# A change to a kernel

A Trainium2 kernel in raw Bass. Each change is traced through the code before it is run; then its result is given, and at the end why.

## The inputs

From the reference program:

~~~python
kernel_name = 'mk_gps_d1_gnn_r16_5ec06f'
~~~

The reference program's inputs, by name, type and shape:

~~~text
x: float32 [625, 768]
src: int32 [20625]
dst: int32 [20625]
edge_weight1: float32 [20625, 1]
L0_gnn_W_ah: float32 [768, 768]
L0_gnn_b_ah: float32 [768]
L0_gnn_W0: float32 [768, 768]
L0_gnn_a_src0: float32 [4, 192]
L0_gnn_a_dst0: float32 [4, 192]
L0_gnn_b0: float32 [768]
L0_gnn_W1: float32 [768, 768]
L0_gnn_a_src1: float32 [4, 192]
L0_gnn_a_dst1: float32 [4, 192]
L0_gnn_b1: float32 [768]
L0_gnn_W2: float32 [768, 768]
L0_gnn_a_src2: float32 [4, 192]
L0_gnn_a_dst2: float32 [4, 192]
L0_gnn_b2: float32 [768]
L0_gnn_W_out: float32 [2304, 768]
L0_gnn_b_out: float32 [768]
L0_mix_w_qkv: float32 [768, 2304]
L0_mix_w_proj: float32 [768, 768]
L0_mix_b_proj: float32 [768]
L0_ffn_W1_w: float32 [768, 2304]
L0_ffn_W1_b: float32 [2304]
L0_ffn_W2_w: float32 [768, 768]
L0_ffn_W2_b: float32 [768]
L0_ffn_r_w: float32 [768, 8]
L0_ffn_r_b: float32 [8]
L0_ffn_fc_w: float32 [8, 768, 3072]
L0_ffn_fc_b: float32 [8, 3072]
L0_ffn_proj_w: float32 [8, 3072, 768]
L0_ffn_proj_b: float32 [8, 768]
L0_ffn_ln1_w: float32 [768]
L0_ffn_ln1_b: float32 [768]
L0_ffn_ln2_w: float32 [768]
L0_ffn_ln2_b: float32 [768]
~~~

## The kernel

This version passes the check below. Parts that the changes do not touch are left out, as marked.

~~~python
from contextlib import ExitStack
import concourse.bass as bass
from concourse import mybir
ALU = mybir.AluOpType
ACT = mybir.ActivationFunctionType
F32, F32R, F16, BF16, I32, U32 = (mybir.dt.float32, mybir.dt.float32r, mybir.dt.float16, mybir.dt.bfloat16,
                                  mybir.dt.int32, mybir.dt.uint32)
AX_X = mybir.AxisListType.X
N, D, E = 625, 768, 20625
NT, TT = 5, 125
TP, HT = 626, 314
KC = D // 128
GH, GC = 4, 192
L = 3
NHD = L * GH
MH = 12
EP = (E + 255) // 256
NO_EDGE = 2000
HID, NE = 4 * D, 8
QC = HID // 2 // 128
RING, RAW = 6, 3
# ... lines 22 to 24 left out
PAIRS = 3
# ... lines 26 to 28 left out
class Psum:
    def __init__(self):
        self.at, self.last, self.when, self.uses, self.clock = {}, {}, [0] * 8, [0] * 8, 0
    def place(self, key, width, banks):
        ok = [b for b in banks if all(x in banks for x in range(b, b + width)) and (width == 1 or b % 2 == 0)]
        home = min(ok, key=lambda b: (max(self.when[b:b + width]), b))
        self.clock += 1
        before = []
        for b in range(home, home + width):
            self.when[b] = self.clock
            if b in self.last and self.last[b] not in before:
                before.append(self.last[b])
            self.last[b] = key
        self.at[key] = (home, self.uses[home], before)
        self.uses[home] += 1
def plan():
    steps, psum = [], Psum()
    slot = [0]
    banks = [0, 1, 2, 3, 6, 7]
    def f_step(name, *args):
        psum.place((name, *args), 2, banks)
        steps.append(("F", name, args, slot[0], (name, *args)))
        slot[0] += 1
# ... lines 52 to 56 left out
    def x_step(name, *args, width=2, where=None):
        psum.place((name, *args), width, where or banks)
        steps.append(("X", name, args, slot[0], (name, *args)))
# ... lines 60 to 68 stand in the diff
        for c in range(CHUNKS):
            todo.append(("chunk", j, c))
# ... lines 71 to 85 left out
    for fo in range(KC):
# ... lines 87 to 99 left out
        if psum.last[b] not in before_sums:
            before_sums.append(psum.last[b])
        psum.last[b] = "heads"
    banks = [0, 1, 2, 3, 7]
# ... lines 104 to 145 left out
    banks = [0, 1, 2, 3, 4, 5, 6, 7]
# ... lines 147 to 153 left out
    for u in range(2):
        for g in range(2):
# ... lines 156 to 161 stand in the diff
    x_step("wT")
    for hp in range(MH // 2):
        if hp >= 2 and hp + 1 < KC:
            f_step("v", hp + 1)
# ... lines 166 to 177 stand in the diff
MOE_USES = [PSUM.uses[2 * p] for p in range(3)]
AGG_AT = [i for i, s in enumerate(STEPS) if s[1] == "agg"]
# ... lines 180 to 196 left out
def gnn_block(nc, a, out):
# ... lines 198 to 204 left out
    def at(name, shape, dt, off):
        size = 2 if dt in (F16, BF16) else 4
        n = size
        for s in shape[1:]:
            n *= s
        assert off % 32 == 0 and base + off + n <= top, (name, off, n)
        return nc.alloc_sbuf_tensor_at(name, shape, dt, offset=base + off)
# ... lines 212 to 219 left out
    f0_hi = at("f0_hi", [128, KC, TP], F32R, F0)
# ... lines 221 to 225 left out
    def small(name, shape, dt=F32):
        n = 4
        for s in shape[1:]:
            n *= s
        t = at(name, shape, dt, o[0])
        o[0] += (n + 31) // 32 * 32
        return t
    ident = small("ident", [128, 128])
    ones = small("ones", [128, 128])
    bias_row = small("bias_row", [60, 128])
    bias_col = small("bias_col", [128, 60])
    stats = small("stats", [128, 2 * KC, 6])
# ... lines 238 to 251 left out
    mix_r = small("mix_r", [128, 2])
    mix_t = small("mix_t", [128, 6])
# ... lines 254 to 256 left out
    gate_idx = small("gate_idx", [1, NE], U32)
    gate_col = small("gate_col", [128, 4])
    z_mv = small("z_mv", [128, KC, 2])
    y_mean = small("y_mean", [128, KC])
# ... lines 261 to 268 stand in the diff
    bsm = small("bsm", [5, 8])
    e_ends = small("e_ends", [EP, 2])
    row_t = small("row_t", [12, N])
    relu_t = small("relu_t", [128, 2, TP])
    B = o[0]
    def span(shape, dt=F32):
        n = 2 if dt in (F16, BF16) else 4
        for s in shape[1:]:
            n *= s
        return (n + 31) // 32 * 32
# ... lines 279 to 283 left out
    gacc = take("gacc", [125, NT, D])
# ... lines 285 to 294 left out
    q_fm = take("q_fm", [128, TP])
    k_fm = take("k_fm", [128, TP])
    t_fm = take("t_fm", [128, TP])
# ... lines 298 to 313 left out
    x_tm = take("x_tm", [125, NT, D])
# ... lines 315 to 327 left out
    z_fm = take("z_fm", [128, KC, TP])
# ... lines 329 to 333 left out
    pj_b = take("pj_b", [125, D])
# ... lines 335 to 340 stand in the diff
    o_tm = at("o_tm", [125, 2, D], F32, B)
    ctx = ExitStack()
    with ctx:
        ps = ctx.enter_context(nc.psum_tensor("ps", [128, 4096], F32))
        AGG = 2048
        MISC = 3584
        sem = lambda name: ctx.enter_context(nc.semaphore(name))
        filled = [sem(f"filled{i}") for i in range(8)]
        freed = [sem(f"freed{i}") for i in range(8)]
        w_landed = [sem(f"w_landed{i}") for i in range(RAW)]
        w_hi_ready, w_lo_ready = sem("w_hi_ready"), sem("w_lo_ready")
        ln_stats, ln_mv = sem("ln_stats"), sem("ln_mv")
        pads, e_col_set, chunk_tile, chunk_used = sem("pads"), sem("e_col_set"), sem("chunk_tile"), sem("chunk_used")
        x_loaded = [sem(f"x_loaded{t}") for t in range(NT)]
# ... lines 355 to 360 left out
        hi_first = sem("hi_first")
        relu_split = sem("relu_split")
        y_split = sem("y_split")
        edges_f, bounds_ready = sem("edges_f"), sem("bounds_ready")
# ... lines 365 to 368 left out
        hs_summed = sem("hs_summed")
        hs_stored = [sem(f"hs_stored{i}") for i in range(3)]
        row_stored = sem("row_stored")
# ... lines 372 to 374 left out
        gacc_set = sem("gacc_set")
# ... lines 376 to 384 left out
        o_stored = [sem("o_stored0"), sem("o_stored1")]
# ... lines 386 to 398 stand in the diff
        def halves(b, m=128):
            return ps[0:m, b + 2:b + 1024].rearrange("p (h c) -> p h c", h=2)[:, :, 0:HT - 1]
        def two(ap):
            return ap.rearrange("p (h c) -> p h c", h=2)
        def tsp(b, m=128):
            return ps[0:m, b + 12:b + 12 + N]
        def wait_filled(eng, key):
            p, u, _ = PSUM.at[key]
            eng.wait_ge(filled[p], u + 1)
        def wait_freed(eng, key):
            p, u, _ = PSUM.at[key]
            eng.wait_ge(freed[p], u + 1)
        class Chain:
            def __init__(self, eng, s):
                self.eng, self.s, self.n = eng, s, 0
            def link(self, ins):
                ins.then_inc(self.s, 1)
                self.n += 1
# ... lines 417 to 423 stand in the diff
                wait_filled(eng, last_reader[n - RING])
        def cols(w, c0, c):
# ... lines 426 to 434 left out
        def t_piece(name, args, i):
            g = args[-2]
            if name == "h":
                w, r0, c0 = a[f"L0_gnn_W{args[0]}"], 0, 0
            elif name == "wo":
                w, r0, c0 = a["L0_gnn_W_out"], D * args[0], 0
            elif name == "proj":
                w, r0, c0 = a["L0_mix_w_proj"], 0, 0
            else:
                w, r0, c0 = a["L0_ffn_W1_w"], 0, D * args[0]
# ... lines 445 to 451 stand in the diff
        assert len(pieces) == MOE0
        @block.sync
        def _(sp):
            for t in range(NT):
                for p0, p1 in ((0, 112), (112, 125)):
                    sp.dma_start(x_tm[p0:p1, t, :], a["x"][TT * t + p0:TT * t + p1, :]).then_inc(x_loaded[t], 16)
            for n, (src, c) in enumerate(pieces):
                if n >= RAW:
# ... lines 460 to 470 stand in the diff
                for src in srcs:
                    sp.wait_ge(w_lo_ready, n - RAW + 1)
                    sp.dma_start(w_raw[:, n % RAW, :].rearrange("p (k n) -> p k n", n=128), src).then_inc(w_landed[n % RAW], 16)
                    n += 1
            for t in range(NT):
                sp.wait_ge(freed[2 * (t % 3)], MOE_USES[t % 3] + 24 + t // 3 + 1)
# ... lines 477 to 481 left out
        def _(pool):
# ... lines 483 to 502 left out
            for t in (f0_hi, f0_lo, f1_hi, f1_lo):
                last = pool.memset(t[:, :, N:TP].bitcast(F32), 0.0)
# ... lines 505 to 527 left out
            def load_as_row(j):
                if j >= 2:
                    pool.wait_ge(head_maxed, NT * (j - 1))
                pool.dma_start(as_row[:, j % 2, :], as_scr[j:j + 1, :].to_broadcast([128, N])).then_inc(asrow_loaded[j % 2], 16)
# ... lines 532 to 538 left out
            def load_h(j):
                if j >= 2:
                    pool.wait_ge(p_used, NT * (j - 1))
                pool.dma_start(h_tm[:, j % 2], h_scr[j].rearrange("(t p) c -> p t c", p=TT)).then_inc(h_loaded[j % 2], 16)
            def mix_pow(f):
                wait_freed(pool, ("mix", f, 1))
                pool.tensor_tensor(mix_r[:, :], mix_sum[:, 1:4:2], neg_half[:, 0:2], ALU.pow).then_inc(mix_rr, 1)
# ... lines 546 to 549 left out
            def store_mz(layer):
                wait_freed(pool, ("mzT", layer))
                pool.dma_start(mz_scr[layer], row_t[0:2 * GH, :]).then_inc(row_stored, 16)
# ... lines 553 to 570 stand in the diff
            load_rows(0)
            load_rows(1)
            store_y(1)
            load_as_row(4)
# ... lines 575 to 580 stand in the diff
                for nxt in AS_ROW_AT.get(j, ()):
                    load_as_row(nxt)
# ... lines 583 to 595 left out
            pool.wait_ge(p_used, NT * NHD)
# ... lines 597 to 602 stand in the diff
            for t in range(NT):
                pool.tensor_tensor(xr[:, t, :], xr[:, t, :], pj_b[:, :], ALU.add).then_inc(xr_ready, 1)
# ... lines 605 to 613 left out
            for hp in range(MH // 2):
# ... lines 615 to 622 left out
                for p0, p1 in ((0, 112), (112, 125)):
# ... lines 624 to 636 stand in the diff
        def _(pe):
            def begin(key):
                home, _, before = PSUM.at[key]
                for k in before:
                    if k == "heads":
                        pe.wait_ge(agg_freed, NHD)
# ... lines 643 to 656 stand in the diff
            def t_product(b, n0, xh, xl, t):
# ... lines 658 to 668 left out
            def transposes(b, src, m=128):
                for t in range(NT):
                    ins = pe.transpose(ps[0:m, b + 12 + TT * t:b + 12 + TT * t + TT], src(t), ident[0:TT, 0:TT])
# ... lines 672 to 684 stand in the diff
                        pe.wait_ge(relu_split, KC)
                elif name == "wo":
                    if args[1:] == (0, 0):
                        pe.wait_ge(relu_split, KC * (args[0] + 2))
                elif args == (0, 0):
# ... lines 690 to 701 stand in the diff
                    t_product(b, n0, xh, xl, args[-1]).then_inc(filled[b // 512], 1)
# ... lines 703 to 734 left out
                elif name == "chunk":
# ... lines 736 to 747 left out
                    for i in range(2 * PAIRS):
                        o = 2 * PAIRS * (n % 2) + i
                        pe.wait_ge(chunk_tile, 2 * PAIRS * n + i + 1)
# ... lines 751 to 753 left out
                    ins.then_inc(chunk_used, 1)
# ... lines 755 to 764 stand in the diff
                                ins = pe.matmul(ps[0:TT, b + c0:b + c0 + w], oh2_d[:, s, 0:TT], oh2_s[:, s, c0:c0 + w],
# ... lines 766 to 810 left out
                elif name == "av":
# ... lines 812 to 817 left out
                    ins.then_inc(filled[b // 512], 1)
                elif name == "mT":
                    t, = args
# ... lines 821 to 826 stand in the diff
                                  ).then_inc(gl_sum, 1)
# ... lines 828 to 830 left out
                    ins.then_inc(gate_mm, 1)
# ... lines 832 to 840 stand in the diff
            def quarter(it):
                n0 = MOE0 + 24 * it
                for c in range(QC):
                    p = c % 3
                    pe.wait_ge(w_lo_ready, n0 + (c + 1))
                    pe.wait_ge(freed[2 * p], MOE_USES[p] + 6 * it + c // 3)
                    f_product(1024 * p, [c % RING], KC, f0_hi, f0_lo).then_inc(filled[2 * p], 1)
                for fo in range(KC):
# ... lines 849 to 851 left out
                    hidden = (lambda k: pe.wait_ge(g_lo, QC * it + (k + 4))) if fo == 0 else None
                    f_product(1024 * p, [(2 * fo) % RING, (2 * fo + 1) % RING], QC, hid_hi, hid_lo, wait_k=hidden
                              ).then_inc(filled[2 * p], 1)
            with pe.Fori(0, 4) as it:
                quarter(it)
            for i in range(2):
# ... lines 858 to 864 stand in the diff
                for c in range(KC):
                    ins = pe.transpose(ps[0:TT, 1024 * p + 128 * c:1024 * p + 128 * c + 128], z_fm[:, c, TT * t:TT * t + TT], ident[:, :])
                ins.then_inc(filled[2 * p], 1)
        @block.scalar
        def _(act):
# ... lines 870 to 893 left out
            def free(ins, key):
                ins.then_inc(freed[PSUM.at[key][0]], 1)
# ... lines 896 to 912 left out
            def normalize(n, src, dst):
                t = n % NT
                act.wait_ge(nmr_ready, n + 1)
                act.activation(dst[:, t, :], src[:, t, :], ACT.Identity, bias=neg_mr[0:TT, t:t + 1],
                               scale=rstd[0:TT, t:t + 1]).then_inc(ln_out, 1)
            def chunks_of(b):
                return ps[:, b + 12:b + 12 + TT * KC].rearrange("p (k n) -> p k n", k=KC)
            def relu_parts(hi, src, bias, key):
# ... lines 921 to 928 left out
                act.activation(hi, t, ACT.Copy).then_inc(hi_first, 1)
            relus = [0]
            hs = 0
# ... lines 932 to 944 stand in the diff
                    j, = args
# ... lines 946 to 962 left out
                elif name == "ah":
                    fo, = args
# ... lines 965 to 982 left out
                elif name == "mix":
                    f, part = args
# ... lines 985 to 996 left out
                elif name == "gT":
# ... lines 998 to 1002 left out
                    k0 = KC * (1 + layer) + k
# ... lines 1004 to 1015 left out
                elif name == "v":
                    fo, = args
# ... lines 1018 to 1025 left out
                elif name == "av":
                    hp, = args
                    wait_filled(act, job)
# ... lines 1029 to 1035 stand in the diff
                                       scale=ln_scale[:, k:k + 1]).then_inc(y_fm_ready, 1)
# ... lines 1037 to 1042 stand in the diff
                act.wait_ge(w_landed[k % RAW], 16 * (MOE0 // RAW + 1) + 128 * it + 16 * (k // RAW))
                act.wait_ge(*moe_reader(it, k - RING))
                act.activation(w_hi[:, k % RING, :], w_raw[:, k % RAW, :], ACT.Copy).then_inc(w_hi_ready, 1)
# ... lines 1046 to 1072 left out
                                split_hi(it, k)
            with act.Fori(0, 3) as it:
# ... lines 1075 to 1081 stand in the diff
        def _(dve):
            chain = Chain(dve, dve_done)
# ... lines 1084 to 1092 left out
            def free(ins, key):
                ins.then_inc(freed[PSUM.at[key][0]], 1)
            def ln_mr(n):
                t = n % NT
                dve.wait_ge(rstd_ready, n + 1)
                dve.scalar_tensor_tensor(out=neg_mr[0:TT, t:t + 1], in0=mv[0:TT, t, 0:1], scalar=-1.0, in1=rstd[0:TT, t:t + 1],
                                         op0=ALU.mult, op1=ALU.mult).then_inc(nmr_ready, 1)
            def ln_tile(n, src):
                t = n % NT
                for g in range(2):
                    ins = dve.bn_stats(stats[0:TT, 2 * t + g, :], src[:, t, 384 * g:384 * g + 384])
                ins.then_inc(ln_stats, 1)
                dve.wait_ge(ln_stats, n + 1)
                dve.bn_aggr(mv[0:TT, t, :], stats[0:TT, 2 * t:2 * t + 2, :]).then_inc(ln_mv, 1)
                dve.wait_ge(ln_mv, n + 1)
                dve.tensor_scalar(var_eps[0:TT, t:t + 1], mv[0:TT, t, 1:2], LN_EPS, None, ALU.add).then_inc(var_ready, 1)
            def chunk_stats(k):
                for g, (c0, c1) in enumerate(((0, 313), (313, N))):
                    ins = dve.bn_stats(stats[:, 2 * k + g, :], z_fm[:, k, c0:c1])
                return ins
            def global_stats(i):
                dve.bn_aggr(gl[:, 0:2], stats[:, :, :]).then_inc(gl_in, 1)
                dve.wait_ge(gl_sum, 2 * i + 1)
                chain.link(dve.tensor_scalar(gl[:, 3:4], ps[:, MISC:MISC + 1], -1.0 / 128, None, ALU.mult))
                chain.link(dve.tensor_tensor(gl[:, 6:7], gl[:, 0:1], gl[:, 3:4], ALU.add))
                dve.scalar_tensor_tensor(out=gl[:, 2:3], in0=gl[:, 6:7], scalar=gl[:, 6:7], in1=gl[:, 1:2],
                                         op0=ALU.mult, op1=ALU.add).then_inc(gl_in, 1)
                dve.wait_ge(gl_sum, 2 * i + 2)
                dve.tensor_scalar(gl[:, 4:5], ps[:, MISC + 1:MISC + 2], float(KC * N) / (N * D - 1), GLN_EPS, ALU.mult,
                                  ALU.add).then_inc(gl_var, 1)
                dve.wait_ge(gl_rstd, i + 1)
                w0 = 36 + 12 * i
                chain.link(dve.tensor_scalar(ln_scale[:, :], bias_col[:, w0:w0 + KC], gl[:, 5:6], None, ALU.mult))
                dve.scalar_tensor_tensor(out=ln_bias[:, :], in0=ln_scale[:, :], scalar=gl[:, 3:4],
                                         in1=bias_col[:, w0 + KC:w0 + 2 * KC], op0=ALU.mult, op1=ALU.add).then_inc(gl_ready, 1)
# ... lines 1128 to 1141 left out
            def head_max(j):
# ... lines 1143 to 1163 left out
            def relu_lo_part(lo, hi, n):
                dve.wait_ge(hi_first, hf[0] + 1)
                hf[0] += 1
# ... lines 1167 to 1177 stand in the diff
            def mask_of(j):
                wait_freed(dve, ("count", j))
                dve.tensor_scalar(mask[:, j, :], count_ds[0:TT, :], 0.0, NEG, ALU.is_equal, ALU.mult).then_inc(mask_ready, 1)
# ... lines 1181 to 1198 stand in the diff
                    wait_filled(dve, job)
# ... lines 1200 to 1210 stand in the diff
                    meets = e_lo5[:, 1, 0:EP]
# ... lines 1212 to 1217 left out
                    for i, (shift, op) in enumerate(((-128.0, ALU.min), (1.0, ALU.max))):
                        chain.link(dve.scalar_tensor_tensor(out=e_lo5[:, 2 + i, 0:EP], in0=iota_f[0:5, 0:EP], scalar=shift,
                                                            in1=meets, op0=ALU.add, op1=ALU.mult))
                        chain.link(dve.tensor_reduce(bsm[:, 2 + i:3 + i], e_lo5[:, 2 + i, 0:EP], AX_X, op))
                    chain.link(dve.tensor_scalar(bsm[:, 4:5], bsm[:, 2:3], 128.0, float(EP - 1), ALU.add, ALU.min))
# ... lines 1223 to 1242 stand in the diff
                    n = CHUNKS * args[0] + args[1] + 1
                    if n < CHUNKS * NT:
# ... lines 1245 to 1251 stand in the diff
                            e = bass.ds(start + q + SPAN, 1)
# ... lines 1253 to 1257 left out
                elif name in ("xnT", "xT", "mT"):
                    t, = args
                    if name == "xT" and t + 2 < NT:
                        ln_mr(NT + t + 2)
# ... lines 1262 to 1267 stand in the diff
                elif name == "gT":
# ... lines 1269 to 1271 left out
                elif name == "h":
# ... lines 1273 to 1287 left out
                    ins.then_inc(hs_summed, 1)
                elif name == "asT":
                    dve.wait_ge(hs_summed, 2 * NT * L)
                    dve.tensor_scalar(as02[:, :, :], asd[:, :, 0:NHD], 0.2, None, ALU.mult).then_inc(as_scaled, 1)
                elif name == "mix":
                    f, part = args
# ... lines 1294 to 1315 stand in the diff
                            dve.wait_ge(y_stored, 32 * f)
                        chain.link(dve.tensor_copy(y_hi[:, :], t_fm[:, :]))
                        dve.tensor_tensor(y_lo[:, :], t_fm[:, :], y_hi[:, :].bitcast(F32), ALU.subtract).then_inc(y_ready, 1)
# ... lines 1319 to 1356 left out
                elif name == "scores":
                    wait_filled(dve, job)
                    for s in range(2):
# ... lines 1360 to 1362 left out
                        ins = dve.tensor_tensor(w_t[r, :, r], v, sm[r, 0:KC].to_broadcast([64, KC, 64]), ALU.subtract)
# ... lines 1364 to 1367 left out
                    dve.tensor_tensor(e_blk[:, :, :], e_blk[:, :, :], sm[:, 2 * KC:3 * KC].to_broadcast([128, KC, 128]),
                                      ALU.mult).then_inc(eblk_ready, 1)
                    free(dve.memset(sm[:, 3 * KC:3 * KC + 1], 0.0), job)
                elif name == "wT":
# ... lines 1372 to 1394 stand in the diff
                    chain.link(dve.tensor_tensor(y_mean[:, :], z_mv[:, :, 0], ln_scale[:, :], ALU.mult))
                    dve.tensor_tensor(y_mean[:, :], y_mean[:, :], ln_bias[:, :], ALU.add).then_inc(gate_in, 1)
# ... lines 1397 to 1407 left out
                    dve.max_index(gate_idx[:, :], gr(24), gr(16)).then_inc(gate_ready, 1)
                    for k in range(2, KC):
                        split_y(k)
                    pump(MOE0, MOE0 + RING)
# ... lines 1412 to 1421 stand in the diff
                    for k in range(KC):
# ... lines 1423 to 1462 left out
            with dve.Fori(0, 3) as it:
# ... lines 1464 to 1469 stand in the diff
                if t >= 2:
                    dve.wait_ge(o_left[t % 2], 32 * (t // 2))
                dve.tensor_tensor(o_tm[:, t % 2, :], ps[0:TT, 1024 * p:1024 * p + D], x2[:, t, :], ALU.add).then_inc(freed[2 * p], 1)
# ... lines 1473 to 1489 left out
~~~

## The check

Each version is built for the chip and then run in the instruction-level simulator with its race detector on. The run must end, and the outputs must be finite and agree with the reference within bounds. A version can fail by a data race, a semaphore race, a deadlock, NaN or inf, wrong values, a read of memory that it has not written, or a refusal by the build. The simulator fills memory that was never written with NaN and refuses most reads of bytes that still belong to an earlier tile.

## Change 1, to the kernel above

~~~diff
--- before.py
+++ after.py
@@ -60,9 +60,10 @@
     def mark(name, *args):
         steps.append(("M", name, args, slot[0], None))
     x_step("edgesT", width=1)
-    x_step("bounds", width=1)
     for t in range(NT):
         x_step("xnT", t)
+        if t == 2:
+            x_step("bounds", width=1)
     x_step("biasT", width=1)
     todo = []
     for j in range(NT):
@@ -156,6 +157,7 @@
             for t in range(NT):
                 t_step("qk", u, g, t)
     x_step("scores")
+    x_step("expert_biasT", width=1)
     f_step("v", 0)
     f_step("v", 1)
     f_step("v", 2)
@@ -166,12 +168,14 @@
         x_step("av", hp)
         if hp >= 3:
             x_step("mT", hp - 3)
-    for t in (3, 4):
-        x_step("mT", t)
-    for fo in range(KC):
-        f_step("w2", fo)
-    banks = [0, 1, 2, 3, 4, 5]
-    x_step("expert_biasT", width=1)
+    for half in range(2):
+        for fo in range(KC):
+            psum.place(("w2", fo, half), 1, banks)
+            steps.append(("H", "w2", (fo, half), slot[0] + fo, ("w2", fo, half)))
+            if half == 0 and fo in (2, 5):
+                x_step("mT", 3 + fo // 3)
+    slot[0] += KC
+    mark("gate")
     return steps, slot[0], psum, before_sums
 STEPS, MOE0, PSUM, BEFORE_SUMS = plan()
 assert MOE0 % RING == 0
@@ -261,8 +265,8 @@
     gl = small("gl", [128, 16])
     ln_scale = small("ln_scale", [128, KC])
     ln_bias = small("ln_bias", [128, KC])
-    fcb_row = small("fcb_row", [4 * QC, 128])
-    pb_row = small("pb_row", [2 * KC, 128])
+    fcb_all = small("fcb_all", [128, 2 * QC * NE])
+    pb_all = small("pb_all", [128, KC * NE])
     fcb = small("fcb", [128, 4 * QC])
     pb = small("pb", [128, 2 * KC])
     bounds = small("bounds", [5, 2], I32)
@@ -335,6 +339,8 @@
     e_blk = take("e_blk", [128, KC, 128])
     w_t = take("w_t", [128, KC, 128])
     o_fm = at("o_fm", [128, 2, TP], F32, B - span([128, 2, TP]))
+    fcb_row = at("fcb_row", [QC * NE, 2, 128], F32, B - span([128, 2, TP]))
+    pb_row = at("pb_row", [KC * NE, 128], F32, B - span([128, 2, TP]) + span([128, 2, 128]))
     sm = take("sm", [128, 8 * KC])
     q_tm = at("q_tm", [125, NT, D], F32, B)
     m_tm = at("m_tm", [125, NT, D], F32, B)
@@ -386,13 +392,14 @@
         m_loaded = [sem(f"m_loaded{t}") for t in range(NT)]
         gl_in, gl_sum, gl_var, gl_rstd, gl_ready = (sem("gl_in"), sem("gl_sum"), sem("gl_var"), sem("gl_rstd"),
                                                     sem("gl_ready"))
+        y_hi_ready = sem("y_hi_ready")
         y_fm_ready, z_set = sem("y_fm_ready"), sem("z_set")
         gate_in, gate_mm, gate_e_in, gate_e, gate_ready, gate_bc = (sem("gate_in"), sem("gate_mm"), sem("gate_e_in"), sem("gate_e"),
                                                            sem("gate_ready"), sem("gate_bc"))
         eb_loaded, eb_ready = sem("eb_loaded"), sem("eb_ready")
         g_v, g_w, g_th, g_q, g_hi, g_lo = (sem("g_v"), sem("g_w"), sem("g_th"), sem("g_q"), sem("g_hi"),
                                            sem("g_lo"))
-        fin_ready, o_left = sem("fin_ready"), [sem("o_left0"), sem("o_left1")]
+        fin_ready, fin_ready_v, o_left = sem("fin_ready"), sem("fin_ready_v"), [sem("o_left0"), sem("o_left1")]
         block = ctx.enter_context(nc.Block())
         def pb0(key):
             return 512 * PSUM.at[key][0]
@@ -417,7 +424,7 @@
                 self.eng.wait_ge(self.s, self.n)
         last_reader = {}
         for kind, _, _, n0, job in STEPS:
-            for i in range({"F": 1, "T": 3}.get(kind, 0)):
+            for i in range({"F": 1, "H": 1, "T": 3}.get(kind, 0)):
                 last_reader[n0 + i] = job
         def slot_free(eng, n):
             if n >= RING:
@@ -445,7 +452,7 @@
             return w[r0:r0 + D, :].rearrange("(k p) n -> p k n", p=128)[:, 2 * i:2 * i + 2, c0 + 384 * g:c0 + 384 * g + 384]
         pieces = []
         for kind, name, args, n0, _ in STEPS:
-            if kind == "F":
+            if kind == "F" or kind == "H" and args[1] == 0:
                 pieces.append((f_piece(name, args), 128))
             elif kind == "T" and args[-1] == 0:
                 pieces += [(t_piece(name, args, i), 384) for i in range(3)]
@@ -460,11 +467,12 @@
                     sp.wait_ge(w_lo_ready, n - RAW + 1)
                 sp.dma_start(w_raw[:, n % RAW, :].rearrange("p (k n) -> p k n", n=c), src).then_inc(w_landed[n % RAW], 16)
             sp.wait_ge(gate_ready, 1)
-            e = [sp.value_load(gate_idx[0:1, i:i + 1], min_val=0, max_val=NE - 1) for i in range(2)]
             n = MOE0
             for it in range(4):
-                fc = a["L0_ffn_fc_w"][bass.ds(e[it // 2], 1)].rearrange("a (k p) n -> (a p) k n", p=128)
-                pj = a["L0_ffn_proj_w"][bass.ds(e[it // 2], 1)].rearrange("a (k p) n -> (a p) k n", p=128)
+                if it % 2 == 0:
+                    e = sp.value_load(gate_idx[0:1, it // 2:it // 2 + 1], min_val=0, max_val=NE - 1)
+                fc = a["L0_ffn_fc_w"][bass.ds(e, 1)].rearrange("a (k p) n -> (a p) k n", p=128)
+                pj = a["L0_ffn_proj_w"][bass.ds(e, 1)].rearrange("a (k p) n -> (a p) k n", p=128)
                 srcs = [fc[:, :, 128 * (QC * (it % 2) + c):128 * (QC * (it % 2) + c + 1)] for c in range(QC)]
                 srcs += [pj[:, QC * (it % 2) + KC * i:QC * (it % 2) + KC * i + KC, 128 * fo:128 * fo + 128]
                          for fo in range(KC) for i in range(2)]
@@ -553,18 +561,16 @@
                 pool.wait_ge(row_stored, 16 * (layer + 2))
             wait_freed(pool, ("asT",))
             pool.dma_start(as_scr, row_t[:, :]).then_inc(row_stored, 16)
-            pool.wait_ge(hs_summed, 2 * NT * L)
-            for t in range(NT):
-                pool.dma_start(gacc[:, t, :], a["L0_gnn_b_out"].rearrange("(a n) -> a n", a=1).to_broadcast([TT, D])).then_inc(gacc_set, 16)
+            pool.wait_ge(row_stored, 16)
+            load_as_row(0)
+            load_as_row(1)
             for q in hs_stored:
                 pool.wait_ge(q, 16 * (2 * NT * L // 3))
-            pool.wait_ge(row_stored, 16)
-            for j in range(2):
-                load_as_row(j)
-                load_h(j)
             load_as_row(2)
+            mix_pow(0)
             load_as_row(3)
-            mix_pow(0)
+            load_h(0)
+            load_h(1)
             store_y(0)
             mix_pow(1)
             store_mz(0)
@@ -575,6 +581,9 @@
             load_as_row(5)
             mix_pow(2)
             store_y(2)
+            pool.wait_ge(hs_summed, 2 * NT * L)
+            for t in range(NT):
+                pool.dma_start(gacc[:, t, :], a["L0_gnn_b_out"].rearrange("(a n) -> a n", a=1).to_broadcast([TT, D])).then_inc(gacc_set, 16)
             for j in range(NHD):
                 if j + 2 < NHD:
                     load_h(j + 2)
@@ -597,6 +606,8 @@
             wait_filled(pool, ("gT", L - 1, 1, 2))
             for p0, p1 in ((0, 112), (112, 125)):
                 pool.dma_start(xr[p0:p1], a["x"].rearrange("(t p) n -> p t n", p=TT)[p0:p1]).then_inc(xr_loaded, 16)
+            pool.dma_start(fcb_row[:, :, :], a["L0_ffn_fc_b"].rearrange("(h e) (k p) -> (e k) h p", p=128, h=2)).then_inc(eb_loaded, 16)
+            pool.dma_start(pb_row[:, :], a["L0_ffn_proj_b"].rearrange("e (k p) -> (e k) p", p=128)).then_inc(eb_loaded, 16)
             pool.dma_start(pj_b[:, :], a["L0_mix_b_proj"].rearrange("(a n) -> a n", a=1).to_broadcast([TT, D])).then_inc(xr_loaded, 16)
             pool.dma_start(qk_b[:, :], a["L0_ffn_W1_b"][0:2 * D].rearrange("(a n) -> a n", a=1).to_broadcast([TT, 2 * D])).then_inc(late_loaded, 16)
             pool.wait_ge(xr_loaded, 48)
@@ -624,13 +635,6 @@
                     pool.dma_start(m_tm[p0:p1, t, :], flat[t, p0:p1, :]).then_inc(m_loaded[t], 16)
             pool.wait_ge(gl_var, 1)
             pool.tensor_tensor(gl[:, 5:6], gl[:, 4:5], neg_half[:, 0:1], ALU.pow).then_inc(gl_rstd, 1)
-            pool.wait_ge(gate_ready, 1)
-            e = [pool.value_load(gate_idx[0:1, i:i + 1], min_val=0, max_val=NE - 1) for i in range(2)]
-            for i in range(2):
-                pool.dma_start(fcb_row[2 * QC * i:2 * QC * i + 2 * QC, :],
-                               a["L0_ffn_fc_b"][bass.ds(e[i], 1)].rearrange("a (k p) -> (a k) p", p=128)).then_inc(eb_loaded, 16)
-                pool.dma_start(pb_row[KC * i:KC * i + KC, :],
-                               a["L0_ffn_proj_b"][bass.ds(e[i], 1)].rearrange("a (k p) -> (a k) p", p=128)).then_inc(eb_loaded, 16)
             pool.wait_ge(gl_var, 2)
             pool.tensor_tensor(gl[:, 5:6], gl[:, 4:5], neg_half[:, 0:1], ALU.pow).then_inc(gl_rstd, 1)
         @block.tensor
@@ -643,14 +647,14 @@
                     else:
                         wait_freed(pe, k)
                 return 512 * home
-            def f_product(b, slots, nk, xh, xl, k0=0, first=True, last=True, wait_k=None):
+            def f_product(b, slots, nk, xh, xl, wait_k=None, halves=((2, 0), (512, TP - HT))):
                 for k in range(nk):
                     if wait_k:
                         wait_k(k)
                     wh = w_hi[:, slots[k // KC], 128 * (k % KC):128 * (k % KC) + 128]
                     wl = w_lo[:, slots[k // KC], 128 * (k % KC):128 * (k % KC) + 128]
                     for i, (w, x) in enumerate(((wh, xh), (wh, xl), (wl, xh))):
-                        for o, c0 in ((2, 0), (512, TP - HT)):
+                        for o, c0 in halves:
                             ins = pe.matmul(ps[:, b + o:b + o + HT], w, x[:, k, c0:c0 + HT],
                                             start=(k == 0 and i == 0), stop=(k == nk - 1 and i == 2))
                 return ins
@@ -672,13 +676,13 @@
                 return ins
             operands = {"ah": (f0_hi, f0_lo), "h": (f1_hi, f1_lo), "mix": (f0_hi, f0_lo), "wo": (f1_hi, f1_lo),
                         "proj": (f0_hi, f0_lo), "qk": (f0_hi, f0_lo), "v": (f0_hi, f0_lo), "w2": (f1_hi, f1_lo)}
-            trips = []
-            def operand_ready(name, args):
+            def operand_ready(kind, name, args):
                 made = {"ah": "xnT", "mix": "xnT", "qk": "xT", "v": "xT", "w2": "mT"}
+                tiles = (args[-1],) if name == "qk" else range(3) if kind == "H" and args[1] == 0 else range(NT)
                 if name == "ah" and args[0] == 0:
                     pe.wait_ge(pads, 1)
                 if name in made:
-                    for t in ((args[-1],) if name == "qk" else range(NT)):
+                    for t in tiles:
                         wait_freed(pe, (made[name], t))
                 elif name == "h":
                     if args[1:] == (0, 0):
@@ -690,12 +694,15 @@
                     pe.wait_ge(y_loaded, 32)
             for kind, name, args, n0, job in STEPS:
                 b = begin(job) if job and name != "count" else 0
-                if kind in "FT":
+                if kind in "FTH":
                     xh, xl = operands[name]
-                    operand_ready(name, args)
+                    operand_ready(kind, name, args)
                 if kind == "F":
                     pe.wait_ge(w_lo_ready, n0 + 1)
                     f_product(b, [n0 % RING], KC, xh, xl).then_inc(filled[b // 512], 1)
+                elif kind == "H":
+                    pe.wait_ge(w_lo_ready, n0 + 1)
+                    f_product(b, [n0 % RING], KC, xh, xl, halves=((0, (TP - HT) * args[1]),)).then_inc(filled[b // 512], 1)
                 elif kind == "T":
                     if args[-1] == 0:
                         pe.wait_ge(w_lo_ready, n0 + 3)
@@ -755,10 +762,9 @@
                 elif name == "count":
                     j, = args
                     b = pb0(job)
-                    if j == 0:
-                        pe.wait_ge(bounds_ready, 1)
-                        trips += [pe.value_load(bounds[q:q + 1, 1:2], min_val=1, max_val=EP) for q in range(NT)]
-                    with pe.Fori(0, trips[j]) as q:
+                    pe.wait_ge(bounds_ready, 1)
+                    trips = pe.value_load(bounds[j:j + 1, 1:2], min_val=1, max_val=EP)
+                    with pe.Fori(0, trips) as q:
                         for s in range(2):
                             pe.wait_ge(oh_ready[j], 2 * q + (s + 1))
                             for c0, w in ((0, 512), (512, N - 512)):
@@ -821,6 +827,13 @@
                     pe.wait_ge(m_loaded[t], 32)
                     chunk_transposes(b, m_tm[:, t, :]).then_inc(filled[b // 512], 1)
                 elif name == "expert_biasT":
+                    pe.wait_ge(eb_loaded, 32)
+                    for h in range(2):
+                        pe.transpose(ps[:, b + QC * NE * h:b + QC * NE * (h + 1)], fcb_row[:, h, :], ident[0:QC * NE, 0:QC * NE])
+                    pe.transpose(ps[:, b + 2 * QC * NE:b + 2 * QC * NE + KC * NE], pb_row[:, :], ident[0:KC * NE, 0:KC * NE]
+                                 ).then_inc(filled[b // 512], 1)
+                elif name == "gate":
+                    wait_freed(pe, PSUM.last[7])
                     for i in range(2):
                         pe.wait_ge(gl_in, i + 1)
                         pe.matmul(ps[:, MISC + i:MISC + i + 1], ones[:, :], gl[:, 2 * i:2 * i + 1], start=True, stop=True
@@ -832,9 +845,6 @@
                     pe.wait_ge(gate_ready, 1)
                     pe.matmul(ps[:, MISC + 16:MISC + 18], ones[0:1, :], gate_row[0:1, 3 * NE:3 * NE + 2], start=True, stop=True
                               ).then_inc(gate_bc, 1)
-                    pe.wait_ge(eb_loaded, 64)
-                    pe.transpose(ps[:, b:b + 4 * QC], fcb_row[:, :], ident[0:4 * QC, 0:4 * QC])
-                    pe.transpose(ps[:, b + 64:b + 64 + 2 * KC], pb_row[:, :], ident[0:2 * KC, 0:2 * KC]).then_inc(filled[b // 512], 1)
             for q in range(6):
                 wait_freed(pe, PSUM.last[q])
             pe.wait_ge(y_split, KC)
@@ -858,7 +868,8 @@
                 pe.wait_ge(gl_in, i + 3)
                 pe.matmul(ps[:, MISC + i:MISC + i + 1], ones[:, :], gl[:, 2 * i:2 * i + 1], start=True, stop=True
                           ).then_inc(gl_sum, 1)
-            pe.wait_ge(fin_ready, KC)
+            pe.wait_ge(fin_ready, KC // 2)
+            pe.wait_ge(fin_ready_v, KC // 2)
             for t in range(NT):
                 p = t % 3
                 pe.wait_ge(freed[2 * p], MOE_USES[p] + 24 + t // 3)
@@ -932,13 +943,13 @@
             for si, (kind, name, args, n0, job) in enumerate(STEPS):
                 for _ in range(SOFT[si]):
                     softmax_step()
-                if kind in "FT":
+                if kind in "FTH":
                     pump(n0)
                 b = pb0(job) if job else 0
                 if name == "edgesT":
+                    normalize(0, x_tm, x_tm)
+                elif name == "bounds":
                     pump(RAW - RING)
-                elif name == "bounds":
-                    normalize(0, x_tm, x_tm)
                 elif name == "biasT":
                     pump(0)
                 elif name == "count":
@@ -1029,7 +1040,7 @@
                     if hp >= 2:
                         act.wait_ge(o_stored[hp % 2], 16 * (hp // 2))
                     free(act.activation(two(o_fm[:, hp % 2, :]), halves(b), ACT.Copy), job)
-                elif name == "expert_biasT":
+                elif name == "gate":
                     act.wait_ge(gl_ready, 1)
                     for k in range(KC):
                         act.activation(z_fm[:, k, 0:N], z_fm[:, k, 0:N], ACT.Identity, bias=ln_bias[:, k:k + 1],
@@ -1037,6 +1048,9 @@
                         if k == 1:
                             act.wait_ge(gate_e_in, 1)
                             act.activation(gate_row[0:1, NE:2 * NE], gate_row[0:1, 0:NE], ACT.Exp).then_inc(gate_e, 1)
+                        if k >= KC // 2:
+                            act.wait_ge(y_fm_ready, k + 1)
+                            act.activation(f0_hi[:, k, 0:N], z_fm[:, k, 0:N], ACT.Copy).then_inc(y_hi_ready, 1)
                     pump(MOE0, MOE0 + RING)
             act.wait_ge(eb_ready, 1)
             def split_hi(it, k):
@@ -1075,7 +1089,7 @@
                 quarter(it, False)
             quarter(3, True)
             act.wait_ge(gl_ready, 2)
-            for k in range(KC):
+            for k in range(KC // 2):
                 act.activation(z_fm[:, k, 0:N], z_fm[:, k, 0:N], ACT.Identity, bias=ln_bias[:, k:k + 1],
                                scale=ln_scale[:, k:k + 1]).then_inc(fin_ready, 1)
         @block.vector
@@ -1167,11 +1181,13 @@
                 dve.tensor_tensor(lo, relu_t[:, n % 2, 0:lo.shape[-1]], hi.bitcast(F32), ALU.subtract).then_inc(relu_split, 1)
             def make_chunk(n):
                 j, c = divmod(n, CHUNKS)
+                if c == 0:
+                    first.append(dve.value_load(bounds[j:j + 1, 0:1], min_val=0, max_val=EP - 1))
                 if n >= 2:
                     dve.wait_ge(chunk_used, n - 1)
                 for i in range(2 * PAIRS):
                     o = 2 * PAIRS * (n % 2) + i
-                    e = bass.ds(first[j][0] + (PAIRS * c + i // 2), 1)
+                    e = bass.ds(first[j] + (PAIRS * c + i // 2), 1)
                     dve.tensor_scalar(oh_s[:, o, :], iota[:, :], e_col[:, 0, i % 2, e], None, ALU.is_equal)
                     dve.tensor_scalar(oh_d[:, o, 0:TT], iota[:, TT * j:TT * j + TT], e_col[:, 1, i % 2, e], None,
                                       ALU.is_equal).then_inc(chunk_tile, 1)
@@ -1181,18 +1197,25 @@
             def chunks_of(b):
                 return ps[:, b + 12:b + 12 + TT * KC].rearrange("p (k n) -> p k n", k=KC)
             hf, hs, first = [0], 0, []
+            def x_tile(t):
+                dve.wait_ge(x_loaded[t], 32)
+                ln_tile(t, x_tm)
+                if t:
+                    ln_mr(t - 1)
             dve.wait_ge(e_loaded, 64)
             for w in range(2):
                 dve.tensor_copy(e_f[:, w, :], e_int[:, w, :]).then_inc(edges_f, 1)
+            x_tile(0)
             dve.wait_ge(edges_f, 2)
             for i, op in enumerate((ALU.min, ALU.max)):
                 dve.tensor_reduce(e_ends[0:EP, i:i + 1], e_f[:, 1, :], AX_X, op).then_inc(edges_f, 1)
+            x_tile(1)
             dve.wait_ge(consts, 3)
             dve.tensor_copy(iota[:, :], iota_f[:, :])
             for si, (kind, name, args, n0, job) in enumerate(STEPS):
                 for _ in range(SOFT[si]):
                     softmax_step()
-                if kind in "FT":
+                if kind in "FTH":
                     pump(n0)
                 b = pb0(job) if job else 0
                 if name == "edgesT":
@@ -1200,11 +1223,7 @@
                     dve.wait_ge(e_col_set, 1)
                     v = ps[:, b:b + 4 * 96].rearrange("p (w s q) -> p (w s) q", w=2, s=2)[:, :, 0:EP]
                     free(dve.tensor_copy(e_col[:, :, :, 0:EP].rearrange("p w s q -> p (w s) q"), v), job)
-                    for t in range(2):
-                        dve.wait_ge(x_loaded[t], 32)
-                        ln_tile(t, x_tm)
-                        if t:
-                            ln_mr(t - 1)
+                    x_tile(2)
                 elif name == "bounds":
                     wait_filled(dve, job)
                     lo, hi = ps[0:5, b:b + EP], ps[0:5, b + 96:b + 96 + EP]
@@ -1223,20 +1242,11 @@
                     chain.link(dve.tensor_tensor(bsm[:, 5:6], bsm[:, 3:4], bsm[:, 4:5], ALU.subtract))
                     chain.link(dve.tensor_scalar(bsm[:, 5:6], bsm[:, 5:6], float(-SPAN), 1.0, ALU.add, ALU.max))
                     dve.tensor_copy(bounds[:, :], bsm[:, 4:6]).then_inc(bounds_ready, 1)
-                    ln_mr(1)
-                    for t in range(2, NT):
-                        dve.wait_ge(x_loaded[t], 32)
-                        ln_tile(t, x_tm)
-                        if t > 2:
-                            ln_mr(t - 1)
-                    ln_mr(NT - 1)
-                    dve.wait_ge(bounds_ready, 1)
-                    first += [(dve.value_load(bounds[q:q + 1, 0:1], min_val=0, max_val=EP - 1),
-                               dve.value_load(bounds[q:q + 1, 1:2], min_val=1, max_val=EP)) for q in range(NT)]
                     pump(RAW - RING)
                 elif name == "biasT":
                     wait_filled(dve, job)
                     free(dve.tensor_copy(bias_col[:, :], ps[:, b:b + 60]), job)
+                    dve.wait_ge(bounds_ready, 1)
                     make_chunk(0)
                     pump(0)
                 elif name == "chunk":
@@ -1245,7 +1255,7 @@
                         make_chunk(n)
                 elif name == "count":
                     j, = args
-                    start, trips = first[j]
+                    start, trips = first[j], dve.value_load(bounds[j:j + 1, 1:2], min_val=1, max_val=EP)
                     with dve.Fori(0, trips) as q:
                         for s in range(2):
                             dve.wait_ge(oh_used[j], 2 * q + (s + 1))
@@ -1262,6 +1272,10 @@
                     hi, lo = (f1_hi, f1_lo) if name == "mT" else (f0_hi, f0_lo)
                     c = slice(TT * t, TT * t + TT)
                     lo_part(lo[:, :, c], hi[:, :, c], chunks_of(b), job)
+                    if name == "xnT" and t < 2:
+                        x_tile(t + 3)
+                        if t == 1:
+                            ln_mr(NT - 1)
                 elif name == "ah":
                     fo, = args
                     relu_lo_part(f1_lo[:, fo, :], f1_hi[:, fo, :], fo)
@@ -1294,22 +1308,21 @@
                     if f == 0 and part == 0:
                         dve.wait_ge(mask_ready, NT)
                         wait_filled(dve, ("countT", NT - 1))
-                    if f == 0 and part < 2:
-                        head_max(2 * part)
-                        head_max(2 * part + 1)
+                    if f < 2 and part < 2:
+                        head_max(2 * f + part)
                     if part == 2:
                         dve.wait_ge(mix_rr, f + 1)
+                        wait_filled(dve, job)
+                        free(dve.scalar_tensor_tensor(out=two(t_fm[:, :]), in0=two(k_fm[:, :]), scalar=mix_r[:, 1:2],
+                                                      in1=halves(b), op0=ALU.mult, op1=ALU.mult), job)
                         chain.link(dve.tensor_tensor(mix_t[:, 0:2], mix_sum[:, 0:4:2], mix_r[:, :], ALU.mult))
                         chain.link(dve.tensor_tensor(mix_t[:, 2:3], mix_t[:, 0:1], mix_t[:, 1:2], ALU.mult))
                         chain.link(dve.tensor_scalar(mix_t[:, 3:4], mix_t[:, 2:3], float(N), None, ALU.add))
                         chain.link(dve.reciprocal(mix_t[:, 4:5], mix_t[:, 3:4]))
                         chain.link(dve.scalar_tensor_tensor(out=mix_t[:, 5:6], in0=mix_r[:, 0:1], scalar=mix_r[:, 1:2],
                                                             in1=mix_t[:, 4:5], op0=ALU.mult, op1=ALU.mult))
-                        chain.link(dve.scalar_tensor_tensor(out=t_fm[:, :], in0=q_fm[:, :], scalar=mix_t[:, 5:6], in1=k_fm[:, :],
+                        chain.link(dve.scalar_tensor_tensor(out=k_fm[:, :], in0=q_fm[:, :], scalar=mix_t[:, 5:6], in1=k_fm[:, :],
                                                             op0=ALU.mult, op1=ALU.mult))
-                        wait_filled(dve, job)
-                        free(dve.scalar_tensor_tensor(out=two(k_fm[:, :]), in0=two(k_fm[:, :]), scalar=mix_r[:, 1:2],
-                                                      in1=halves(b), op0=ALU.mult, op1=ALU.mult), job)
                         wait_freed(dve, job)
                         chain.link(dve.tensor_tensor(t_fm[:, :], t_fm[:, :], k_fm[:, :], ALU.mult))
                         if f:
@@ -1372,23 +1385,33 @@
                     wait_filled(dve, job)
                     free(dve.tensor_copy(w_t[:, :, :].rearrange("p k c -> p (k c)"), ps[:, b:b + 128 * KC]), job)
                 elif name == "w2":
-                    fo, = args
+                    fo, half = args
                     wait_filled(dve, job)
-                    dve.wait_ge(z_set, fo + 1)
-                    v = two(z_fm[:, fo, :])
-                    free(dve.scalar_tensor_tensor(out=v, in0=halves(b), scalar=bias_col[:, 30 + fo:31 + fo], in1=v,
-                                                  op0=ALU.add, op1=ALU.add), job)
-                    wait_freed(dve, job)
-                    chain.link(chunk_stats(fo))
-                    ins = dve.bn_aggr(z_mv[:, fo, :], stats[:, 2 * fo:2 * fo + 2, :])
-                    if fo == KC - 1:
-                        chain.link(ins)
-                        global_stats(0)
+                    if half == 0:
+                        dve.wait_ge(z_set, fo + 1)
+                    v = z_fm[:, fo, 313 * half:313 * half + 313]
+                    free(dve.scalar_tensor_tensor(out=v, in0=ps[:, b + half:b + half + 313], scalar=bias_col[:, 30 + fo:31 + fo],
+                                                  in1=v, op0=ALU.add, op1=ALU.add), job)
+                    if half:
+                        wait_freed(dve, ("w2", fo, 0))
+                        wait_freed(dve, job)
+                        chain.link(chunk_stats(fo))
+                        ins = dve.bn_aggr(z_mv[:, fo, :], stats[:, 2 * fo:2 * fo + 2, :])
+                        if fo == KC - 1:
+                            chain.link(ins)
+                            global_stats(0)
                 elif name == "expert_biasT":
+                    wait_filled(dve, job)
+                    dve.tensor_copy(fcb_all[:, :], ps[:, b:b + 2 * QC * NE])
+                    free(dve.tensor_copy(pb_all[:, :], ps[:, b + 2 * QC * NE:b + 2 * QC * NE + KC * NE]), job)
+                elif name == "gate":
                     gr = lambda i, n=NE: gate_row[0:1, i:i + n]
                     def split_y(k):
-                        dve.wait_ge(y_fm_ready, k + 1)
-                        chain.link(dve.tensor_copy(f0_hi[:, k, 0:N], z_fm[:, k, 0:N]))
+                        if k < KC // 2:
+                            dve.wait_ge(y_fm_ready, k + 1)
+                            chain.link(dve.tensor_copy(f0_hi[:, k, 0:N], z_fm[:, k, 0:N]))
+                        else:
+                            dve.wait_ge(y_hi_ready, k - KC // 2 + 1)
                         dve.tensor_tensor(f0_lo[:, k, 0:N], z_fm[:, k, 0:N], f0_hi[:, k, 0:N].bitcast(F32), ALU.subtract
                                           ).then_inc(y_split, 1)
                     dve.wait_ge(gl_ready, 1)
@@ -1412,10 +1435,13 @@
                     dve.wait_ge(gate_bc, 1)
                     for i in range(2):
                         chain.link(dve.tensor_copy(gate_col[:, i:4:2], ps[:, MISC + 16:MISC + 18]))
-                    wait_filled(dve, job)
-                    dve.tensor_copy(fcb[:, :], ps[:, b:b + 4 * QC]).then_inc(eb_ready, 1)
-                    free(dve.tensor_copy(pb[:, :], ps[:, b + 64:b + 64 + 2 * KC]), job)
-                    wait_freed(dve, job)
+                    wait_freed(dve, ("expert_biasT",))
+                    for i in range(2):
+                        e = dve.value_load(gate_idx[0:1, i:i + 1], min_val=0, max_val=NE - 1)
+                        dve.tensor_copy(fcb[:, 2 * QC * i:2 * QC * i + 2 * QC], fcb_all[:, bass.ds(e * (2 * QC), 2 * QC)])
+                        ins = dve.tensor_copy(pb[:, KC * i:KC * i + KC], pb_all[:, bass.ds(e * KC, KC)])
+                    ins.then_inc(eb_ready, 1)
+                    dve.wait_ge(eb_ready, 1)
                     chain.link(dve.tensor_scalar(ln_scale[:, :], pb[:, 0:KC], gate_col[:, 0:1], None, ALU.mult))
                     chain.link(dve.scalar_tensor_tensor(out=ln_bias[:, :], in0=pb[:, KC:2 * KC], scalar=gate_col[:, 2:3],
                                                         in1=ln_scale[:, :], op0=ALU.mult, op1=ALU.add))
@@ -1464,6 +1490,10 @@
                 quarter(it, False)
             chain.link(quarter(3, True))
             global_stats(1)
+            dve.wait_ge(gl_ready, 2)
+            for k in range(KC // 2, KC):
+                dve.tensor_scalar(z_fm[:, k, 0:N], z_fm[:, k, 0:N], ln_scale[:, k:k + 1], ln_bias[:, k:k + 1], ALU.mult, ALU.add
+                                  ).then_inc(fin_ready_v, 1)
             for t in range(NT):
                 p = t % 3
                 dve.wait_ge(filled[2 * p], MOE_USES[p] + 24 + t // 3 + 1)
~~~

### Trace

1. Hunks in order.
 - plan: `bounds` follows xnT 2. `expert_biasT` follows `scores`. w2 becomes kind "H", two one-bank halves. A mark `gate` ends the plan.
 - Buffers: `fcb_all`, `pb_all` are new. `fcb_row` [96,2,128] and `pb_row` [48,128] move to `B - span([128, 2, TP])`.
 - Semaphores: `y_hi_ready` and `fin_ready_v`.
 - `last_reader` and `pieces` handle "H". sp and dve load registers late.
 - pool: row loads reordered, gacc load later, bias loads moved behind `wait_filled(pool, ("gT", L - 1, 1, 2))`, old expert loads removed.
 - PE: `halves`, `operand_ready`, "H", `trips` per tile, and gate split from the bias transposes.
 - act: normalize(0) earlier, f0_hi for k of 3 and up, half of the final affine.
 - dve: x_tile, mix part 2 reordered, w2 halves, bias selection by register, the other final half.

2. Edge start. Could `bounds` be read too early? `dve.wait_ge(bounds_ready, 1)` stands before make_chunk(0), and PE waits before its value_load. x_tile runs 0, 1, 2 (edgesT), then 3 and 4 (xnT 0 and 1). ln_mr runs 0 to 3 inside x_tile and 4 at xnT 1. All five tiles are covered once.

3. w2 halves. TP=626, HT=314, so half 0 multiplies columns 0..313 and half 1 columns 312..625. Reads are `ps[b + half : b + half + 313]`, giving columns 0..312 and 313..625. Each output is 314 floats in one bank of 512. Half 0 waits for mT tiles 0 to 2 (columns 0..374), enough for 0..313; half 1 waits for all five. mT 3 follows fo=2 and mT 4 follows fo=5, both before half 1. Both halves use slots n0 to n0+5 and `last_reader` keeps the half 1 job, so weights stay. chunk_stats waits for both frees. `pump` is left out, so its bound cannot be checked.

4. Gate. Can the MISC columns collide with bank 7? `wait_freed(pe, PSUM.last[7])` closes that for the last tenant. Banks 0 to 5 are drained before the quarters by `for q in range(6)`. For f0_hi, act handles k=3,4,5 after y_fm_ready k+1, and DVE waits y_hi_ready 1, 2, 3. The final affine gives fin_ready 3 and fin_ready_v 3; PE waits KC//2=3 on each.

5. Expert bias contents. QC=12 and NE=8. `(h e) (k p) -> (e k) h p` has e=4 and k=24: 96 partitions. After the transposes, column 96h + 24e + k is expert·24 + k, which matches `bass.ds(e * (2 * QC), 2 * QC)`. pb uses 48 columns at 192..239, selected by e·6. Two DMAs raise eb_loaded to 32, the value PE waits for. pb is read after `dve.wait_ge(eb_ready, 1)`. The old 64-count wait went with its loads.

6. Where do `fcb_row` and `pb_row` lie? The last `small` is `relu_t` [128, 2, TP]: 4·2·626=5008 bytes, rounded to 5024, and `B = o[0]` follows directly. span([128,2,TP]) is also 5024. So `B - span(...)` is exactly the start of `relu_t`. `fcb_row` takes bytes 0..1023 on 96 partitions and `pb_row` bytes 1024..1535 on 48. `relu_t` slot 0 is bytes 0..2503, slot 1 2504..5007. The new rows lie in slot 0. Before the change both had their own space.

7. Later tenant: act writes o_fm at `av` after wait_filled. PE makes `av` after the bias transposes in program order, and the Trainium skill's TensorE page states matmuls complete in program order. That side closes.

8. Earlier tenant: does anything order the last use of relu_t slot 0 before the pool DMAs? relu_lo_part reads `relu_t[:, n % 2, ...]` on DVE after act's Copy raises hi_first. PE waits `relu_split, KC * (args[0] + 2)` before `wo`, so each gT layer makes six relus; `k0 = KC * (1 + layer) + k` agrees. In layer 2 the indices are 18..23. Slot 0 is used by 18, 20, 22, and 22 belongs to the fifth gT.

9. The pool stream is `wait_filled(pool, ("gT", L - 1, 1, 2))`, two xr DMAs, then fcb_row and pb_row. No wait stands between them. filled says that PE has written the sixth gT. The consumer of the fifth is act (relu into slot 0, Copy out of slot 0), then DVE (subtract reading slot 0). Filling the sixth requires the earlier tenants of its own bank to be freed. The last printed bank list before those steps, [0,1,2,3,7], gives two width-2 homes, so the sixth would not need the fifth's free. Intermediate lines and PE's gT lines are left out.

10. Even a free of the fifth would not cover it: relu_parts frees PSUM before or around its Copy, and DVE's slot 0 read follows hi_first. The only printed wait on relu_split is PE's before `wo`. Pool has none. The xr wait of 48 stands after the DMAs. So act's write and read of slot 0 and DVE's read have no printed order with the DMA write.

11. Does pool's earlier `p_used, NT * NHD` close it? It counts consumption of head products, which precede the fifth gT. It says nothing on the fifth gT's relu.

12. Mix part 2. Previously `q_fm` was read by a chained operation before the freeing one; now `free(...)` on t_fm comes first and `q_fm` is read by the last mix_t step. If act's next mix part 0 takes only freed(mix, f, 2) as leave to overwrite q_fm, that is another unordered pair. Those act lines are left out, so this stays a suspicion. The values agree: t = k·r1·psum and k = q·c·k, multiplied after `wait_freed`.

13. Row loads. load_as_row(2) needs head_maxed 5, from head_max(0) at mix (0,0); load_as_row(3) needs 10, from mix (0,1), before mix_pow(0) is needed by part 2. load_as_row(4) needs 15, by mix (1,0). No cycle is seen. gacc loads stand before the head loop.

14. Weighing. The remaining hunks close on the printed lines. The new bias DMAs write relu_t slot 0 behind a PE completion, while act and DVE still own the fifth gT's relu there. A detector that follows ordering should report it; q_fm is a second candidate of the same kind. The forecast is a data race, with doubt only from the unseen gT lines.

Verdict before the run: it fails with a data race (chance of passing: 24 in 100).

### Result

The version failed with a data race.

~~~text
RaceCondition: Single-core race (core 0)
WRITE(fcb_row_141) without proper synchronization with prior op READ(relu_t_96) which is DVE instruction #1112, but this WRITE is only synchronized with DVE instructions through #1110. The current op is SDMA packets on SWDGE queue 0 (qPoolDynamic) engines 0,1,2,3,4,5,6,7,8,9,10,11,12,13,14,15 (#109 on engine 0).
Prior Instruction I-12590 : DVE TensorTensor wait:S[hi_first]>=28 out=[dt.float32r@f1_lo_55_set+2504:[[3756, 128], [1, 625]]] in=[dt.float32@relu_t_96_set:[[1252, 128], [1, 625]], dt.float32@f1_hi_54_set+2504:[[3756, 128], [1, 625]]] op=AluOpType.subtract  update:S[relu_split]++1
Current Instruction I-1141 :  PL DMACopy out=[dt.float32@fcb_row_141_set:[[256, 96], [128, 2], [1, 128]]] in=[dt.float32@in_L0_ffn_fc_b_dram_set:[[128, 96], [12288, 2], [1, 128]]] queue=qPoolDynamic mode=Copy oob_is_err=True cce_op=AluOpType.bypass single_packet=False ant_dge_precooked=False  update:S[eb_loaded]+=16
~~~

## Trying a fix

Steps 8 to 10 found it: WRITE(fcb_row_141) meets DVE #1112 reading relu_t slot 0; offset 2504 = 4·626 names the fifth relu, while Pool's order reaches only #1110. Both bias DMAs need all 24 relu_split counts, KC·(L + 1), which PE already awaits before layer 2's `wo`.

~~~diff
--- before.py
+++ after.py
@@ -607,4 +607,5 @@
             for p0, p1 in ((0, 112), (112, 125)):
                 pool.dma_start(xr[p0:p1], a["x"].rearrange("(t p) n -> p t n", p=TT)[p0:p1]).then_inc(xr_loaded, 16)
+            pool.wait_ge(relu_split, KC * (L + 1))
             pool.dma_start(fcb_row[:, :, :], a["L0_ffn_fc_b"].rearrange("(h e) (k p) -> (e k) h p", p=128, h=2)).then_inc(eb_loaded, 16)
             pool.dma_start(pb_row[:, :], a["L0_ffn_proj_b"].rearrange("e (k p) -> (e k) p", p=128)).then_inc(eb_loaded, 16)
~~~

The count of 24 follows DVE's last subtract, and DVE's hi_first waits carry act's writes and copies of relu_t with it, so both row loads come after every tenant. PE awaits the same count, so it is reachable unless a left-out gT line needs a later Pool step. The unseen `pump` and the w2 halves and gate, which run later, could still hide a second fault; the q_fm suspicion precedes the reported race and is therefore less likely. Chance of passing: 85 in 100.

The patched version passed the check.

The pass confirms that the wait cures the race and that it is reachable; the patched version was not run on a chip. "Both bias DMAs need all 24" is false: both rows lie in slot 0, whose last subtract is the 23rd. The 24th, for slot 1, is one count of extra order. The row loads, and Pool's loads behind them, now also wait for the last relus. "After every tenant" holds for the relus alone: `o_fm` takes the same bytes later, as step 7 says. No hunk is proven alone.

## Why change 1 failed

The deciding rule is from the Trainium skill's architecture page: engines run in parallel and are ordered only through semaphores. PE's `filled` says nothing of what DVE has yet to read. In the passing kernel both rows had their own `small` bytes, so their loads needed no order after the reads of `relu_t`. On a chip bias values could enter `f1_lo`; likely harm, not run.

The trace in hindsight. Steps 6 and 8 to 10 decided it.

Step 10 has one false sentence: "The only printed wait on relu_split is PE's before `wo`". PE also has `pe.wait_ge(relu_split, KC)` before `h`. The conclusion stands, since that wait counts only the first `KC` relus.

Step 9 rested on a printed bank list with the lines after it left out, and the `q_fm` doubt of step 12 on left-out act lines. The patched version keeps that reordering and passed, which settles the `q_fm` pair for the simulator only.

To carry over. When a buffer is moved onto a scratch buffer's bytes, list every engine that last reads or writes the scratch and check that the new writer is ordered after each, for example by a wait on that engine's semaphore or through a chain of waits that reaches it; a PE `filled` wait covers only PE's own earlier work and what PE had itself waited for, not the DVE read downstream.
